# A change to a kernel

A Trainium2 kernel in Tile for eight cores. Each change is traced through the code before it is run; then its result is given, and at the end why.

## The inputs

From the reference program:

~~~python
kernel_name = 'mk_perceiver_d1_seqx_r4_216559'
~~~

The reference program's inputs, by name, type and shape, before any split over the cores:

~~~text
x: bfloat16 [1, 256, 512]
ctx_512: bfloat16 [1, 4096, 128]
L0_xattn_Wq: bfloat16 [2048, 512]
L0_xattn_w_kc_q: bfloat16 [16, 128, 384]
L0_xattn_w_kc_kv: bfloat16 [16, 128, 128]
L0_xattn_W_qr: bfloat16 [16, 384, 64]
L0_xattn_W_kr: bfloat16 [16, 128, 64]
L0_xattn_Wo: bfloat16 [512, 2048]
L0_attn_ln_w: bfloat16 [512]
L0_attn_ln_b: bfloat16 [512]
L0_attn_W_in: bfloat16 [512, 1536]
L0_attn_W_out: bfloat16 [512, 512]
L0_ffn_w1: bfloat16 [1408, 512]
L0_ffn_w2: bfloat16 [512, 1408]
L0_ffn_w3: bfloat16 [1408, 512]
~~~

## The kernel

This version passes the check below. Parts that the changes do not touch are left out, as marked.

~~~python
from contextlib import ExitStack
import numpy as np
import ml_dtypes
from concourse import mybir
import concourse.bass as bass
from concourse.mybir import AluOpType as A, ActivationFunctionType as AF, AxisListType as AX, EngineType as ET
BF = mybir.dt.bfloat16
F32 = mybir.dt.float32
G8 = [list(range(8))]
ALLAX = ("core_a", "core_b", "hbm")
MAGIC = 12582912.0
EPS = 1e-5
# ... lines 13 to 26 left out
def _tables():
# ... lines 28 to 31 left out
    tok = np.array([2 * p + qt for qt in range(2) for p in range(128)], dtype=np.float64)
# ... lines 33 to 49 left out
    C = np.ones((256, 2, 4, 32))
    C[..., :16] = np.cos(ang)[:, None, None, :]
    S = np.zeros((256, 2, 4, 16))
# ... lines 53 to 55 left out
    C[:, 0] *= sc
    S[:, 0] *= sc
    tab = np.concatenate([C.reshape(256, 256), S.reshape(256, 128)], axis=1)
    rtab = np.zeros((8, 128, 384), np.float32)
    for r in range(8):
        for g in range(4):
            rtab[r, 32 * g:32 * g + 32] = tab[32 * r:32 * r + 32]
    return qtab, kvtab, rtab.astype(np.float32)
def _consts():
    bf = ml_dtypes.bfloat16
    ident = np.eye(128, dtype=np.float32)
    sel = np.zeros((128, 2, 4, 32), np.float32)
    for r in range(8):
        for a in range(16):
            for qt in range(2):
                sel[16 * r + a, qt, :, 2 * a + qt] = 1.0
    i32 = np.tile(np.eye(32, dtype=np.float32), (4, 4))
    bones = np.kron(np.eye(4, dtype=np.float32), np.ones((32, 32), np.float32))
    return np.concatenate([ident, sel.reshape(128, 256), i32, bones], axis=1).astype(bf)
def kernel(tc, ins, outs):
    nc = tc.nc
    V, S, P, T = nc.vector, nc.scalar, nc.gpsimd, nc.tensor
# ... lines 78 to 81 left out
    d_rtab = nc.inline_tensor(rtab_h, name="rtab")
    d_cst = nc.inline_tensor(cst_h, name="cstb")
# ... lines 84 to 95 left out
    w1, w2, w3 = ins["L0_ffn_w1"], ins["L0_ffn_w2"], ins["L0_ffn_w3"]
    out = outs[0]
    def mm(o, l, r, start=True, stop=True):
        return T.matmul(o, lhsT=l, rhs=r, start=start, stop=stop)
    with ExitStack() as stack, tc.sbuf_pool(name="sb", bufs=1) as sb, tc.sbuf_pool(name="wk", bufs=1) as wk, tc.manual_schedule():
# ... lines 101 to 103 left out
        cst = sb.tile([128, 640], BF, name="cst")
        wqn = sb.tile([128, 2, 512], BF, name="wqn")
        wkr = sb.tile([128, 2, 64], BF, name="wkr")
        wkcq_t = sb.tile([128, 2, 384], BF, name="wkcq_t")
        qtab = sb.tile([128, 3, 2, 256], BF, name="qtab")
        wqr = sb.tile([128, 3, 2, 64], BF, name="wqr")
        wkv_t = sb.tile([128, 2, 128], BF, name="wkv_t")
        wo_t = sb.tile([128, 4, 256], BF, name="wo_t")
        xr4 = sb.tile([128, 512], BF, name="xr4")
        rtab = sb.tile([128, 384], F32, name="rtab")
# ... lines 114 to 121 stand in the diff
        pid = nc.sync.partition_id()
        S.dma_start(out=kv[:], in_=ctx[0].rearrange("(p j) d -> p j d", j=4))
        S.dma_start(out=cst[:, 0:128], in_=d_cst[:, 0:128])
        nc.sync.dma_start(out=kvt[:].rearrange("p s j d -> p s (j d)"), in_=d_kvtab[bass.ds(pid, 1), :, :].rearrange("o p (s f) -> p (o s) f", s=2))
        nc.sync.dma_start(out=wqn[:], in_=Wq.rearrange("(h k) d -> k h d", h=2))
        nc.sync.dma_start(out=wkr[:], in_=Wkr.rearrange("h d r -> d h r"))
        for h in range(2):
            nc.sync.dma_start(out=wqr[:, :, h, :], in_=Wqr[h].rearrange("(c p) r -> p c r", p=128))
        nc.sync.dma_start(out=wkcq_t[:], in_=wkcq.rearrange("h k q -> k h q"))
        nc.sync.dma_start(out=qtab[:], in_=d_qtab[:, :].rearrange("p (c s f) -> p c s f", c=3, s=2))
        ident = cst[:, 0:128]
# ... lines 133 to 152 stand in the diff
        KT = [sb.tile([128, 8, 256], BF, name=f"KT{i}") for i in range(2)]
        xc = sb.tile([128, 2, 512], BF, name="xc")
        hT = sb.tile([128, 4, 2, 128], BF, name="hT")
        wqT = sb.tile([128, 4, 2, 128], BF, name="wqT")
        qkT = sb.tile([128, 2, 256], BF, name="qkT")
        wqrT = sb.tile([128, 576], BF, name="wqrT")
        wkrT = sb.tile([128, 128], BF, name="wkrT")
        Wt = sb.tile([128, 2, 2, 3, 128], BF, name="Wt")
        RS = sb.tile([128, 256], F32, name="RS")
        D2 = sb.tile([128, 2, 128], F32, name="D2")
# ... lines 163 to 177 stand in the diff
        lwT = sb.tile([128, 8], F32, name="lwT")
        brep = sb.tile([128, 4, 32], BF, name="brep")
        xcL = sb.tile([128, 128], F32, name="xcL")
        xcN = sb.tile([32, 512], BF, name="xcN")
        mux = sb.tile([128, 2], F32, name="mux")
        ctxN = sb.tile([128, 4, 128], BF, name="ctxN")
        ctxT = sb.tile([128, 4, 128], BF, name="ctxT")
        rden = sb.tile([128, 2, 2], F32, name="rden")
        recv = sb.tile([128, 2, 514], BF, name="recv")
        wsr = sb.tile([128, 8, 4], F32, name="wsr")
        KTR = sb.tile([128, 8, 128], BF, name="KTR")
        VR = sb.tile([128, 8, 128], BF, name="VR")
        fr = sb.tile([32, 8, 512], BF, name="fr")
        cc = stack.enter_context(tc.collective(
            replica_groups=G8, sems=13,
            shared_outs=[KT[0][:], KT[1][:], KV[0][:], KV[1][:], wsr[:], Q1[:], Q3[:], recv[:], KTR[:], VR[:], Q2[:], fr[:]]))
# ... lines 194 to 198 left out
        px_ = stack.enter_context(tc.psum_pool(name="px", bufs=1))
        def X(shape, dt, nm):
            return px_.tile(shape, dt, name=nm, tag="X", bufs=2)
        def OA(shape, dt, nm):
            return px_.tile(shape, dt, name=nm, tag="OA", bufs=1)
        def OB(shape, dt, nm):
            return px_.tile(shape, dt, name=nm, tag="OB", bufs=1)
        def dummy(scr, n, cols=256):
            for _ in range(n):
                mm(scr[:, 0:cols], warm[:, 0:128], warm[:, 0:cols])
        with tc.psum_pool(name="ps", bufs=1) as ps:
            def SS(nm):
                return ps.tile([128, 2, 512], F32, name=nm, tag="S", bufs=2)
            def SB(nm):
                return ps.tile([128, 2, 1024], BF, name=nm, tag="S", bufs=2)
            scr = OA([128, 512], F32, "scr")
            dummy(scr, 8, 512)
# ... lines 216 to 219 left out
            jx = wk.tile([128, 512], BF, name="jx")
            vv = wk.tile([128, 2], F32, name="vv")
            rs = wk.tile([128, 2], F32, name="rs")
            S.copy(jx[:, 0:2], warm[:, 0:2])
            S.activation(jx[:], xt[:, 1, :], AF.Copy, accum_out=sx[:, 0:1])
            V.bn_stats(st[:], xt[:, 0, :])
            V.bn_aggr(mv[:], st[:])
            V.tensor_scalar(mu_1[:], sx[:, 0:1], 1.0 / 512.0, None, A.mult)
            V.tensor_scalar(xc[:, 0, :], xt[:, 0, :], mv[:, 0:1], None, A.subtract)
            V.tensor_scalar(xc[:, 1, :], xt[:, 1, :], mu_1[:], None, A.subtract)
            S.activation(jx[:], xc[:, 1, :], AF.Square, accum_out=sx[:, 1:2])
# ... lines 231 to 233 left out
            V.tensor_tensor(t1[:], kv[:], kvt[:, 0], A.mult)
            V.tensor_tensor(t2[:, :, 0:64], kv[:, :, 64:128], kvt[:, 1, :, 0:64], A.mult)
            V.tensor_tensor(t2[:, :, 64:128], kv[:, :, 0:64], kvt[:, 1, :, 64:128], A.mult)
            ph = [SB("ph"), SB("ph")]
            for i in range(2):
                for c in range(4):
                    T.transpose(ph[i][:, 0, c * 128:(c + 1) * 128], xc[:, i, c * 128:(c + 1) * 128], ident)
            S.copy(hT[:, :, 0, :], ph[0][:, 0, 0:512].rearrange("p (c k) -> p c k", c=4))
            V.tensor_copy(hT[:, :, 1, :], ph[1][:, 0, 0:512].rearrange("p (c k) -> p c k", c=4))
            V.tensor_tensor(kf, t1[:], t2[:], A.add)
            V.tensor_scalar(vv[:, 0:1], mv[:, 1:2], EPS, None, A.add)
            V.tensor_scalar(vv[:, 1:2], sx[:, 1:2], 1.0 / 512.0, EPS, A.mult, A.add)
            P.tensor_tensor(rs[:], vv[:], mhalf[:], A.pow)
            for i in range(2):
                P.tensor_scalar(D2[:, i, :], ident, rs[:, i:i + 1], None, A.mult)
            pw = [OB([128, 512], BF, "pw0"), X([128, 512], BF, "pw1")]
            for h in range(2):
                for c in range(4):
                    T.transpose(pw[h][:, c * 128:(c + 1) * 128], wqn[:, h, c * 128:(c + 1) * 128], ident)
            S.copy(wqT[:, :, 0, :], pw[0][:].rearrange("p (c k) -> p c k", c=4))
            V.tensor_copy(wqT[:, :, 1, :], pw[1][:].rearrange("p (c k) -> p c k", c=4))
            ptr = X([128, 512], BF, "ptr")
            for j in range(4):
                T.transpose(ptr[:, j * 128:(j + 1) * 128], kvr[:, j, 0:128], ident)
            S.copy(kvTa[:], ptr[:, 0:256])
            anchor = S.copy(kvTb[:], ptr[:, 256:512])
# ... lines 260 to 267 left out
            pr = X([128, 512], BF, "pr")
            for c in range(3):
                T.transpose(pr[:, c * 128:(c + 1) * 128], wqr[:, c].rearrange("p h r -> p (h r)"), ident)
            T.transpose(pr[:, 384:512], wkr[:].rearrange("p h r -> p (h r)"), ident)
# ... lines 272 to 275 left out
            for h in range(2):
                for c in range(4):
                    mm(pq[h][:, 0, 0:256], wqT[:, c, h, :], hT[:, c, :, :], start=(c == 0), stop=(c == 3))
            V.tensor_copy(qkT[:, 0, :], pq[0][:, 0, 0:256])
            S.copy(qkT[:, 1, :], pq[1][:, 0, 0:256])
            def wtil(v, tiles):
                for c in range(3):
                    for h in range(2):
                        mm(tiles[h][:, c * 128:(c + 1) * 128], wqrT[64 * h:64 * h + 64, 192 * v + 128 * c:192 * v + 128 * c + 128], wkrT[64 * h:64 * h + 64, :])
            qcs = []
            def qbig(c):
                pb = SS("pb")
                for h in range(2):
                    mm(pb[:, 0, h * 256:(h + 1) * 256], wkcq_t[:, h, c * 128:(c + 1) * 128], qkT[:, h, :])
                qb = wk.tile([128, 2, 256], BF, name="qb", bufs=3)
                S.copy(qb[:].rearrange("p h q -> p (h q)"), pb[:, 0, :])
                qc = wk.tile([128, 2, 2, 256], BF, name="qc", bufs=3)
                for v in range(2):
                    eng = P if (c, v) == (0, 1) else V
                    eng.tensor_tensor(qc[:, v], qb[:], qtab[:, c, v:v + 1, :].broadcast_to([128, 2, 256]), A.mult)
                qcs.append(qc)
            pwt = [OB([128, 384], F32, "pwt0"), X([128, 384], F32, "pwt1")]
# ... lines 298 to 300 left out
            dummy(scr, 1)
            qbig(0)
            prs = X([128, 256], F32, "prs")
            mm(prs[:], onef[:], D2[:].rearrange("p i f -> p (i f)"))
            qbig(1)
            S.copy(RS[:], prs[:])
            pwt = [OB([128, 384], F32, "pwt2"), X([128, 384], F32, "pwt3")]
            wtil(1, pwt)
            qbig(2)
            for h in range(2):
                S.copy(Wt[:, h, 1].rearrange("p c d -> p (c d)"), pwt[h][:])
            dummy(scr, 5)
            pqt = [X([128, 256], F32, "pqt0"), OB([128, 256], F32, "pqt1")]
            order = [(0, 0), (1, 0), (1, 1), (2, 0), (2, 1), (0, 1)]
            for c, v in order:
                for h in range(2):
                    mm(pqt[h][:], Wt[:, h, v, c, :], qcs[c][:, v, h, :], start=(c == 0 and v == 0), stop=(c == 0 and v == 1))
            for h in range(2):
                V.tensor_tensor(qT[:, h, :], pqt[h][:], RS[:], A.mult)
            def later(out_, in_):
# ... lines 321 to 341 stand in the diff
                s_ = SS("s_")
                for l in range(2):
                    mm(s_[:, l, :], KT[t][:, r, l * 128:(l + 1) * 128], qT[:].rearrange("p h q -> p (h q)"))
                pp = wk.tile([128, 2, 512], BF, name="pp", bufs=4)
                S.activation(pp[:], s_[:], AF.Exp)
                return pp
            def av(g, pp):
                t, r = g // 8, g % 8
                for l in range(2):
                    for k in range(4):
                        mm(po[k // 2][:, k % 2, 0:129], pp[:, l, k * 128:(k + 1) * 128],
                           KV[t][:, r, l * 130:l * 130 + 129], start=(g == 0 and l == 0 and k % 2 == 0), stop=(g == 15 and l == 1 and k % 2 == 1))
# ... lines 354 to 361 stand in the diff
            def wsum_b():
                wsum = late["ws"]
                pwx = X([128, 3], F32, "pwx")
                mm(pwx[:], onef[:], wsum[:])
# ... lines 366 to 411 stand in the diff
                n = 128 * ns
                ka = wk.tile([128, 256], F32, name="ka", bufs=2)
                kb = wk.tile([128, 8, 8, 2], F32, name="kb", bufs=2)
                s0 = src[:, o:o + n]
                sv = s0.rearrange("p (s i w) -> p s i w", s=4 * ns, w=2)
                tv = rtab[:, 256 + c0 // 2:256 + c0 // 2 + n // 2].rearrange("p (s i w) -> p s i w", s=4 * ns, w=2)
                V.tensor_tensor(ka[:, 0:n], s0, rtab[:, c0:c0 + n], A.mult)
                V.tensor_tensor(kb[:, 0:4 * ns, :, 0], sv[:, :, 0:8, 1], tv[:, :, :, 0], A.mult)
                V.tensor_tensor(kb[:, 0:4 * ns, :, 1], sv[:, :, 0:8, 0], tv[:, :, :, 1], A.mult)
                kav = ka[:, 0:n].rearrange("p (s f) -> p s f", s=4 * ns)
                if rr is None:
                    dv = dst.rearrange("p (s f) -> p s f", s=4 * ns)
                    V.tensor_tensor(dv[:, :, 0:16], kav[:, :, 0:16], kb[:, 0:4 * ns].rearrange("p s i w -> p s (i w)"), A.add)
                    V.tensor_copy(dv[:, :, 16:32], kav[:, :, 16:32])
                else:
                    V.tensor_tensor(kav[:, :, 0:16], kav[:, :, 0:16], kb[:, 0:4 * ns].rearrange("p s i w -> p s (i w)"), A.add)
                    V.scalar_tensor_tensor(dst, ka[:, 0:n], rr, bias, A.mult, A.add)
            def win_a():
                pl = X([128, 8], BF, "pl")
                T.transpose(pl[:], lr[:], ident[0:8, 0:8])
                V.tensor_copy(lwT[:], pl[:])
                V.tensor_copy(brep[:], lwT[:, 4:8].unsqueeze(2).broadcast_to([128, 4, 32]))
            def win_b():
                pbw = X([128, 384], F32, "pbw")
                for b in range(4):
                    for g in range(4):
                        mm(pbw[32 * g:32 * g + 32, :], brep[:, b, :],
# ... lines 439 to 446 stand in the diff
                V.bn_stats(st2[:], xr4[:])
                V.bn_aggr(mux[:], st2[:])
                for c in range(4):
                    sl = slice(32 * c, 32 * c + 32)
                    V.tensor_scalar(xcL[sl, :], xr4[sl, c * 128:(c + 1) * 128], mux[sl, 0:1], None, A.subtract)
# ... lines 452 to 458 stand in the diff
                V.tensor_scalar(nmw[:], sm[:], 1.0 / 512.0, None, A.mult)
                V.tensor_copy(wom[:], nmw[:])
                for b in range(4):
                    V.tensor_scalar(wop[:, b, :], wout[:, b, :], nmw[:, b:b + 1], None, A.subtract)
            def wsum_r():
# ... lines 464 to 474 stand in the diff
                    pps.append(scores(g + 2))
                av(g, pps[g])
                for f in sides.get(g, []):
                    f()
# ... lines 479 to 503 stand in the diff
            for j in range(4):
                T.transpose(px[:, j * 128:(j + 1) * 128], qo[:, j * 176:j * 176 + 128], ident)
            for j in range(4):
                T.transpose(px2[:, j * 128:(j + 1) * 128], qo[:, j * 176 + 128:j * 176 + 176], ident)
            S.copy(sA[:], px[:])
            S.copy(sB[:], px2[:])
        with tc.psum_pool(name="pt", bufs=1, reuse_waits="tile") as pt:
            def B(tag, shape, dt, nm):
                return pt.tile(shape, dt, name=nm, tag=tag, bufs=1)
# ... lines 513 to 533 stand in the diff
            v2 = wk.tile([128, 2], F32, name="v2")
            rr = sb.tile([128, 2], F32, name="rr")
# ... lines 536 to 542 stand in the diff
                for b in range(4):
                    for g in range(4):
                        mm(dst[32 * g:32 * g + 32, :], YT[:, b, :],
                           wp[:, b, s * 512 + g * 128:s * 512 + g * 128 + 128], start=(b == 0), stop=(b == 3))
            kf2 = wk.tile([128, 128], BF, name="kf2")
            rope(pK, 128, kf2[:], 1, rr[:, 0:1], bwr[:, 128:256], 0)
# ... lines 549 to 561 stand in the diff
            wait(9, VR[:])
            wait(5, Q1[:])
            wait(6, Q3[:])
            wait(10, Q2[:, 0:8, :])
            wait(11, Q2[:, 8:11, :])
            xrc = sb.tile([128, 128], F32, name="xrc")
            xrh = sb.tile([128, 128], BF, name="xrh")
            xrl = sb.tile([128, 128], BF, name="xrl")
# ... lines 570 to 600 stand in the diff
                    T.transpose(pP[hh % 2][:, hh // 2, i, :], Pn[:, hh, i * 128:(i + 1) * 128], ident)
                if hh % 2 == 0:
                    V.tensor_copy(PTs[:, hh], pP[0][:, hh // 2])
                else:
                    S.copy(PTs[:, hh], pP[1][:, hh // 2])
            rd = wk.tile([128, 4], F32, name="rd")
            V.reciprocal(rd[:], den[:])
            Dq = wk.tile([128, 4, 32], BF, name="Dq")
            V.tensor_tensor(Dq[:], i32x4[:, 0:32].unsqueeze(1).broadcast_to([128, 4, 32]), rd[:].unsqueeze(2).broadcast_to([128, 4, 32]), A.mult)
            pC = B("C", [128, 128], F32, "pC")
            pRD = LT("pRD")
            mm(pRD[:, 0:128], bones, Dq[:].rearrange("p h q -> p (h q)"))
            RDs = wk.tile([128, 128], F32, name="RDs")
            V.tensor_copy(RDs[:], pRD[:, 0:128])
            for hh in range(4):
                for i in range(2):
                    for g in range(4):
                        mm(pC[32 * g:32 * g + 32, 32 * hh:32 * hh + 32], VR[:, 2 * g + i, 32 * hh:32 * hh + 32], PTs[:, hh, i, 32 * g:32 * g + 32], start=(i == 0), stop=(i == 1))
            c2T = wk.tile([128, 4, 32], BF, name="c2T")
            V.tensor_tensor(c2T[:].rearrange("p h q -> p (h q)"), pC[:], RDs[:], A.mult)
# ... lines 621 to 642 stand in the diff
            V.tensor_scalar(tq[:], x2c[:], rc[:], 127.0, A.mult, A.mult)
            xq = wk.tile([128, 128], BF, name="xq")
# ... lines 645 to 664 stand in the diff
            V.tensor_scalar(hsa[:], sab[:, 0:1], 0.5, None, A.mult)
            kk = wk.tile([128, 1], F32, name="kk")
            V.tensor_tensor(kk[:], hsa[:], sab[:, 1:2], A.mult)
# ... lines 668 to 709 stand in the diff
            fo = sb.tile([128, 128], BF, name="fo")
            V.scalar_tensor_tensor(fo[:], pO[:, 0:128], sh[:], x2f[:], A.mult, A.add)
            send(12, fr[:].rearrange("t r (c f) -> t r c f", c=4), fo[:], repeat="R (c t) f -> S t R c f", sizes={"c": 4})
            wait(12, fr[:])
            nc.sync.dma_start(out=out[0].rearrange("(r t) f -> t r f", r=8), in_=fr[:])
~~~

## The check

Each version is built for the chip and then run in the instruction-level simulator with its race detector on. The run must end, and the outputs must be finite and agree with the reference within bounds. A version can fail by a data race, a semaphore race, a deadlock, NaN or inf, wrong values, a read of memory that it has not written, or a refusal by the build. The simulator fills memory that was never written with NaN and refuses most reads of bytes that still belong to an earlier tile. Tile gives a tile its slot at its first write; tiles of one tag take their slots in the order in which the code first writes them, while other ready work may be reordered; a deadlock over slots is found when the kernel is built. The race detector takes semaphore waits and drains, with what follows from them, as order. Queue order serves between TensorE's matmuls and transposes, except in the row-tile case below; on another engine it does not order a compute instruction's write after an earlier compute instruction's read, whatever the distance. It also counts as data races, when nothing orders them, two engines on one PSUM bank and 32-partition quadrant, reads included; two matmuls from different row tiles of one tiling mode into one bank and quadrant; and two Pool instructions in which different Q7 cores both read or both write the same 16 partitions, the cores being counted from each operand's start partition. A wait on an engine's compute instruction covers its earlier compute instructions. Most reads of SBUF or PSUM bytes last written under another tensor's name are refused, padding included.

## Change 1, to the kernel above

~~~diff
--- before.py
+++ after.py
@@ -114,8 +114,8 @@
         win = sb.tile([128, 4, 1536], BF, name="win")
         wout = sb.tile([128, 4, 512], BF, name="wout")
         lr = sb.tile([8, 128], BF, name="lr")
-        w1n = sb.tile([88, 2, 512], BF, name="w1n")
-        w3n = sb.tile([88, 2, 512], BF, name="w3n")
+        w1n = sb.tile([128, 6, 128], BF, name="w1n")
+        w3n = sb.tile([128, 6, 128], BF, name="w3n")
         w2n = sb.tile([128, 4, 176], BF, name="w2n")
         late = {}
         nc.sync.dma_start(out=xt[:], in_=x[0].rearrange("(p i) d -> p i d", i=2))
@@ -133,20 +133,27 @@
         sel4 = cst[:, 128:384].rearrange("p (q c t) -> p q (c t)", q=2, c=4)
         i32x4 = cst[:, 384:512]
         bones = cst[:, 512:640]
+        c512 = sb.tile([128, 1], BF, name="c512")
+        V.memset(c512[:], 1.0 / 512.0)
+        wmf = sb.tile([128, 2], F32, name="wmf")
+        wmb = sb.tile([128, 2], BF, name="wmb")
         warm = sb.tile([128, 512], BF, name="warm")
         V.memset(warm[:], 0.0)
         onef = sb.tile([128, 128], F32, name="onef")
         V.memset(onef[:], 1.0)
         mhalf = sb.tile([128, 2], F32, name="mhalf")
         V.memset(mhalf[:], -0.5)
+        magc = sb.tile([128, 1], F32, name="magc")
+        V.memset(magc[:], MAGIC)
         wst = sb.tile([128, 4], F32, name="wst")
         V.memset(wst[:], 0.0)
         kvr = sb.tile([128, 4, 130], BF, name="kvr")
         V.memset(kvr[:, :, 128:130], 1.0)
         par = sb.tile([128, 2, 514], BF, name="par")
         V.memset(par[:, :, 513:514], 0.0)
-        qbd = sb.tile([128, 4, 4, 32], BF, name="qbd")
-        P.memset(qbd[:], 0.0)
+        P.memset(w1n[:, 5, :], 0.0)
+        P.memset(w3n[:, 5, :], 0.0)
+        P4 = sb.tile([128, 128], F32, name="P4")
         kvTa = sb.tile([128, 256], BF, name="kvTa")
         kvTb = sb.tile([128, 256], BF, name="kvTb")
         KV = [sb.tile([128, 8, 260], BF, name=f"KV{i}") for i in range(2)]
@@ -163,15 +170,15 @@
         qT = sb.tile([128, 2, 256], BF, name="qT")
         M = sb.tile([128, 2, 512], BF, name="M")
         Mm = sb.tile([128, 2], BF, name="Mm")
-        Q1 = sb.tile([128, 8, 4, 176], BF, name="Q1")
-        Q3 = sb.tile([128, 8, 4, 176], BF, name="Q3")
+        Q1 = sb.tile([128, 8, 4, 192], BF, name="Q1")
+        Q3 = sb.tile([128, 8, 4, 192], BF, name="Q3")
         Q2 = sb.tile([128, 11, 512], BF, name="Q2")
-        sn1 = sb.tile([128, 704], BF, name="sn1")
-        sn3 = sb.tile([128, 704], BF, name="sn3")
+        sn1 = sb.tile([128, 768], BF, name="sn1")
+        sn3 = sb.tile([128, 768], BF, name="sn3")
         sA = sb.tile([128, 512], BF, name="sA")
         sB = sb.tile([48, 512], BF, name="sB")
         swb = sb.tile([128, 3], F32, name="swb")
-        wp = win
+        wp = sb.tile([128, 4, 1536], BF, name="wp")
         wop = sb.tile([128, 4, 512], BF, name="wop")
         wom = sb.tile([128, 4], BF, name="wom")
         bwr = sb.tile([128, 384], F32, name="bwr")
@@ -321,21 +328,23 @@
                 i = nc.sync.dma_start(out=out_, in_=in_)
                 tc.add_manual_dep(i.ins, anchor.ins.name, SYNC, reason="after kv")
                 return i
-            later(w1n[:], w1.rearrange("(i p) d -> p i d", p=88))
-            later(w3n[:], w3.rearrange("(i p) d -> p i d", p=88))
+            for wn, w in ((w1n, w1), (w3n, w3)):
+                for c in range(4):
+                    later(wn[32 * c:32 * c + 32, 0:5, :], w[0:160, c * 128:(c + 1) * 128].rearrange("(k h) f -> h k f", h=32))
+                    later(wn[32 * c:32 * c + 16, 5, :], w[160:176, c * 128:(c + 1) * 128])
             later(w2n[:], w2.rearrange("(j p) c -> p j c", p=128))
+            for c in range(4):
+                later(xr4[32 * c:32 * c + 32, :], x[0, bass.ds(pid * 32, 32), :])
             later(wo_t[:], Wo.rearrange("(j p) c -> p j c", p=128))
             later(wkv_t[:], wkckv.rearrange("h k d -> k h d"))
             later(lr[0:4, :].rearrange("q (c f) -> q c f", c=4), lnw.rearrange("(c q f) -> q c f", c=4, q=4))
             later(lr[4:8, :].rearrange("q (c f) -> q c f", c=4), lnb.rearrange("(c q f) -> q c f", c=4, q=4))
-            later(cst[:, 128:640], d_cst[:, 128:640])
-            later(rtab[:], d_rtab[bass.ds(pid, 1), :, :].rearrange("o p f -> (o p) f"))
-            for c in range(4):
-                later(xr4[32 * c:32 * c + 32, :], x[0, bass.ds(pid * 32, 32), :])
             for g in range(4):
                 later(wout[32 * g:32 * g + 32], Wout[128 * g:128 * g + 128, :].rearrange("(hh dh) f -> dh hh f", dh=32))
+            later(cst[:, 128:640], d_cst[:, 128:640])
             for c in range(4):
                 later(win[32 * c:32 * c + 32], Win[128 * c:128 * c + 128, :].rearrange("(b f) n -> f b n", b=4))
+            later(rtab[:], d_rtab[bass.ds(pid, 1), :, :].rearrange("o p f -> (o p) f"))
             po = [OA([128, 2, 256], F32, "poA"), OB([128, 2, 256], F32, "poB")]
             def scores(g):
                 t, r = g // 8, g % 8
@@ -354,8 +363,8 @@
             thp = wk.tile([128, 3], F32, name="thp")
             thn = wk.tile([128, 3], F32, name="thn")
             def wsum_a():
-                V.tensor_reduce(wst[0:88, 0:1], w1n[:].rearrange("p i d -> p (i d)"), AX.X, A.add, apply_absolute_value=True)
-                V.tensor_reduce(wst[0:88, 1:2], w3n[:].rearrange("p i d -> p (i d)"), AX.X, A.add, apply_absolute_value=True)
+                V.tensor_reduce(wst[:, 0:1], w1n[:].rearrange("p i d -> p (i d)"), AX.X, A.add, apply_absolute_value=True)
+                V.tensor_reduce(wst[:, 1:2], w3n[:].rearrange("p i d -> p (i d)"), AX.X, A.add, apply_absolute_value=True)
                 V.tensor_reduce(wst[:, 2:3], w2n[:].rearrange("p j c -> p (j c)"), AX.X, A.add, apply_absolute_value=True)
                 send(4, wsr[:], wst[:], repeat="R p f -> S p R f")
                 wait(4, wsr[:])
@@ -366,46 +375,44 @@
                 V.tensor_scalar(swb[:], pwx[:], 1.0 / (1408.0 * 512.0), EPS, A.mult, A.max)
                 V.tensor_scalar(thp[:], swb[:], 0.5, None, A.mult)
                 V.tensor_scalar(thn[:], swb[:], -0.5, None, A.mult)
+            def M_m():
+                pwm = X([128, 2], F32, "pwm")
+                for h in range(2):
+                    for j in range(4):
+                        mm(pwm[:, h:h + 1], wo_t[:, j, h * 128:(h + 1) * 128], c512[:], start=(j == 0), stop=(j == 3))
+                V.tensor_copy(wmf[:], pwm[:])
+                V.tensor_copy(wmb[:], wmf[:])
             def M_a(h):
                 pw_ = X([128, 512], BF, "pw_")
                 for j in range(4):
                     T.transpose(pw_[:, j * 128:(j + 1) * 128], wo_t[:, j, h * 128:(h + 1) * 128], ident)
                 woT = wk.tile([128, 512], BF, name="woT", bufs=2)
-                V.tensor_copy(woT[:], pw_[:])
+                V.tensor_scalar(woT[:], pw_[:], wmf[:, h:h + 1], None, A.subtract)
                 late["woT", h] = woT
             def M_b(h):
                 pm = X([128, 512], F32, "pm")
                 mm(pm[:], wkv_t[:, h, :], late["woT", h][:])
-                mf = wk.tile([128, 512], F32, name="mf")
-                ms_ = wk.tile([128, 2], F32, name="ms_", bufs=2)
-                S.activation(mf[:], pm[:], AF.Copy, accum_out=ms_[:, 0:1])
-                V.tensor_scalar(ms_[:, 1:2], ms_[:, 0:1], 1.0 / 512.0, None, A.mult)
-                V.tensor_copy(Mm[:, h:h + 1], ms_[:, 1:2])
-                V.tensor_scalar(M[:, h, :], mf[:], ms_[:, 1:2], None, A.subtract)
-            def quant(wn, k, np_, perm):
+                if h:
+                    V.tensor_copy(M[:, h, :], pm[:])
+                else:
+                    S.copy(M[:, h, :], pm[:])
+            def M_c():
+                pmm = X([128, 2], F32, "pmm")
+                for h in range(2):
+                    mm(pmm[:, h:h + 1], wkv_t[:, h, :], wmb[:, h:h + 1])
+                V.tensor_copy(Mm[:], pmm[:])
+            def quant(wn, k):
                 n = wn.shape[1] * wn.shape[2]
                 wf = wn[:].rearrange("p i d -> p (i d)")
-                qa = wk.tile([128, 1024], BF, name="qa", bufs=1)
-                qb2 = wk.tile([128, 1024], BF, name="qb2", bufs=1)
-                V.tensor_scalar(qa[0:np_, 0:n], wf, thp[0:np_, k:k + 1], None, A.is_gt)
-                V.tensor_scalar(qb2[0:np_, 0:n], wf, thn[0:np_, k:k + 1], None, A.is_lt)
-                qo = wk.tile([128, 1024], BF, name="qo", bufs=2)
-                if perm:
-                    for i in range(2):
-                        q_, a_, b_ = (t[0:np_, i * 512:(i + 1) * 512] for t in (qo, qa, qb2))
-                        V.tensor_tensor(q_.rearrange("p (b c f) -> p c b f", c=4, b=4), a_.rearrange("p (c b f) -> p c b f", c=4, b=4),
-                                        b_.rearrange("p (c b f) -> p c b f", c=4, b=4), A.subtract)
-                else:
-                    V.tensor_tensor(qo[0:np_, 0:n], qa[0:np_, 0:n], qb2[0:np_, 0:n], A.subtract)
+                qa = wk.tile([128, 768], BF, name="qa", bufs=1)
+                qb2 = wk.tile([128, 768], BF, name="qb2", bufs=1)
+                V.tensor_scalar(qa[:, 0:n], wf, thp[:, k:k + 1], None, A.is_gt)
+                V.tensor_scalar(qb2[:, 0:n], wf, thn[:, k:k + 1], None, A.is_lt)
+                qo = wk.tile([128, 768], BF, name="qo", bufs=2)
+                V.tensor_tensor(qo[:, 0:n], qa[:, 0:n], qb2[:, 0:n], A.subtract)
                 late["qo", k] = qo
             def q13(k, sn, Qd, sem):
-                qo = late["qo", k]
-                px = X([128, 4, 176], BF, "px")
-                for i in range(2):
-                    for b in range(4):
-                        T.transpose(px[:, b, 88 * i:88 * i + 88],
-                                    qo[0:88, i * 512 + b * 128:i * 512 + (b + 1) * 128], ident[0:88, 0:88])
-                V.tensor_copy(sn[:], px[:].rearrange("p c f -> p (c f)"))
+                V.transpose(sn[:].rearrange("p (b k t) -> p k b t", b=4, k=6), late["qo", k][:].rearrange("p (k b f) -> p k b f", k=6, b=4))
                 send(sem, Qd[:].rearrange("p r b f -> p r (b f)"), sn[:], repeat="R p f -> S p R f")
             def rope(src, c0, dst, ns, rr=None, bias=None, o=None):
                 o = c0 if o is None else o
@@ -439,8 +446,10 @@
                            win[:, b, :].rearrange("p (s g f) -> p s g f", s=3, g=4)[:, :, g, :], start=(b == 0), stop=(b == 3))
                 rope(pbw, 0, bwr[:, 0:256], 2)
                 V.tensor_copy(bwr[:, 256:384], pbw[:, 256:384])
-            def win_c():
-                for b in range(4):
+            def win_c(b):
+                if b == 3:
+                    S.activation(wp[:, b, :], win[:, b, :], AF.Copy, scale=lwT[:, b:b + 1])
+                else:
                     V.tensor_scalar(wp[:, b, :], win[:, b, :], lwT[:, b:b + 1], None, A.mult)
             def side_x():
                 st2 = wk.tile([128, 6], F32, name="st2")
@@ -452,7 +461,7 @@
                 V.tensor_scalar(xcN[:], xr4[0:32, :], mux[0:32, 0:1], None, A.subtract)
             def side_wout():
                 sm = wk.tile([128, 4], F32, name="sm_")
-                jk = wk.tile([128, 512], BF, name="jk")
+                jk = jx
                 for b in range(4):
                     V.tensor_scalar(jk[:], wout[:, b, :], 0.0, 0.0, A.add, A.add, accum_out=sm[:, b:b + 1])
                 nmw = wk.tile([128, 4], F32, name="nmw")
@@ -464,11 +473,11 @@
                 wsum = wk.tile([128, 3], F32, name="wsum")
                 V.tensor_reduce(wsum[:], wsr[:, :, 0:3].rearrange("p r f -> p f r"), AX.X, A.add)
                 late["ws"] = wsum
-            sides = {2: [wsum_a, side_x], 4: [lambda: M_a(0), lambda: M_a(1), wsum_r], 5: [lambda: M_b(0), lambda: M_b(1)],
-                     7: [wsum_b, lambda: quant(w1n, 0, 88, True)], 8: [win_a],
-                     10: [lambda: q13(0, sn1, Q1, 5), lambda: quant(w3n, 1, 88, True)],
-                     11: [side_wout], 13: [lambda: q13(1, sn3, Q3, 6)],
-                     14: [win_b], 15: [win_c]}
+            sides = {2: [wsum_a, side_x, lambda: P.tensor_copy(P4[:], i32x4)], 4: [M_m], 5: [lambda: M_a(0), lambda: M_a(1), wsum_r],
+                     6: [wsum_b, lambda: quant(w1n, 0), lambda: q13(0, sn1, Q1, 5)],
+                     8: [lambda: M_b(0), lambda: M_b(1), M_c, lambda: quant(w3n, 1), lambda: q13(1, sn3, Q3, 6)],
+                     10: [win_a], 11: [side_wout],
+                     13: [lambda: win_c(0), lambda: win_c(1), lambda: win_c(2)]}
             pps = [scores(0), scores(1)]
             for g in range(16):
                 if g + 2 < 16:
@@ -479,25 +488,29 @@
             for h in range(2):
                 V.reciprocal(rden[:, h, :], po[h][:, :, 128])
             for qt in range(2):
-                S.activation(ctxN[:, qt, :], po[0][:, qt, 0:128], AF.Copy, scale=rden[:, 0, qt:qt + 1])
-                V.tensor_scalar(ctxN[:, 2 + qt, :], po[1][:, qt, 0:128], rden[:, 1, qt:qt + 1], None, A.mult)
-            pct = X([128, 512], BF, "pct")
-            for k in (0, 2, 1, 3):
-                T.transpose(pct[:, k * 128:(k + 1) * 128], ctxN[:, k, :], ident)
-            V.tensor_copy(ctxT[:].rearrange("p k d -> p (k d)"), pct[:])
+                S.activation(ctxN[:, 2 * qt, :], po[0][:, qt, 0:128], AF.Copy, scale=rden[:, 0, qt:qt + 1])
+                V.tensor_scalar(ctxN[:, 2 * qt + 1, :], po[1][:, qt, 0:128], rden[:, 1, qt:qt + 1], None, A.mult)
+            pct = [X([128, 256], BF, "pct0"), X([128, 256], BF, "pct1")]
+            for qt in range(2):
+                for h in range(2):
+                    T.transpose(pct[qt][:, h * 128:(h + 1) * 128], ctxN[:, 2 * qt + h, :], ident)
+            V.tensor_copy(ctxT[:, 0:2, :].rearrange("p k d -> p (k d)"), pct[0][:])
+            S.copy(ctxT[:, 2:4, :].rearrange("p k d -> p (k d)"), pct[1][:])
             pM = [SS("pM0"), SS("pM1")]
             pmn = X([128, 2], F32, "pmn")
             for qt in range(2):
                 for h in range(2):
-                    mm(pM[qt][:, 0, :], ctxT[:, 2 * h + qt, :], M[:, h, :], start=(h == 0), stop=(h == 1))
+                    mm(pM[qt][:, 0, :], ctxT[:, 2 * qt + h, :], M[:, h, :], start=(h == 0), stop=(h == 1))
                 for h in range(2):
-                    mm(pmn[:, qt:qt + 1], ctxT[:, 2 * h + qt, :], Mm[:, h:h + 1], start=(h == 0), stop=(h == 1))
-            S.copy(par[:, 0, 0:512], pM[0][:, 0, :])
-            V.tensor_copy(par[:, 1, 0:512], pM[1][:, 0, :])
+                    mm(pmn[:, qt:qt + 1], ctxT[:, 2 * qt + h, :], Mm[:, h:h + 1], start=(h == 0), stop=(h == 1))
+            V.tensor_copy(par[:, 0, 0:512], pM[0][:, 0, :])
+            S.copy(par[:, 1, 0:512], pM[1][:, 0, :])
             V.tensor_copy(par[:, :, 512], pmn[:])
             send(7, recv[:], par[:], rearrange="R (S a) q f -> S (R a) q f")
             wait(7, recv[:])
-            quant(w2n, 2, 128, False)
+            win_c(3)
+            win_b()
+            quant(w2n, 2)
             qo = late["qo", 2]
             px = OB([128, 512], BF, "pxa")
             px2 = X([48, 512], BF, "pxb")
@@ -513,21 +526,22 @@
             def LT(nm):
                 return X([128, 130], F32, nm)
             scr = B("D", [128, 512], F32, "scr2")
-            dummy(scr, 14)
             L1 = LT("L1")
             R1 = OA([128, 512], F32, "R1")
+            for qt in range(2):
+                mm(L1[:, 128:129], sel4[:, qt, :], recv[:, qt, 512:513], start=(qt == 0), stop=(qt == 1))
             for c in range(4):
                 for qt in range(2):
                     mm(L1[32 * c:32 * c + 32, 0:128], sel4[:, qt, 0:32], recv[:, qt, c * 128:(c + 1) * 128], start=(qt == 0), stop=(qt == 1))
             for qt in range(2):
                 mm(R1[:], sel4[:, qt, :], recv[:, qt, 0:512], start=(qt == 0), stop=False)
             mm(R1[:], i32x4[0:32, :], xcN[:], start=False, stop=True)
-            for qt in range(2):
-                mm(L1[:, 128:129], sel4[:, qt, :], recv[:, qt, 512:513], start=(qt == 0), stop=(qt == 1))
             Yb = wk.tile([128, 128], BF, name="Yb")
             V.tensor_tensor(Yb[:], L1[:, 0:128], xcL[:], A.add)
             YT = wk.tile([128, 4, 32], BF, name="YT")
             V.transpose(YT[:].rearrange("p b t -> p (b t)"), Yb[:])
+            L1s = wk.tile([128, 130], F32, name="L1s")
+            S.copy(L1s[:, 0:129], L1[:, 0:129])
             jq = wk.tile([128, 512], BF, name="jq")
             ss1 = wk.tile([128, 1], F32, name="ss1")
             S.activation(jq[:], R1[:], AF.Square, accum_out=ss1[:])
@@ -536,7 +550,6 @@
             V.tensor_scalar(v2[:, 0:1], ss1[:], (1.0 + EPS) / 512.0, EPS * EPS, A.mult, A.add)
             V.tensor_scalar(v2[:, 1:2], ss1[:], 1.0 / 512.0, EPS, A.mult, A.add)
             P.tensor_tensor(rr[:], v2[:], mhalf[:], A.pow)
-            dummy(scr, 3)
             pK = OB([128, 128], F32, "pK")
             pVQ = B("A", [128, 2, 128], F32, "pVQ")
             for s, dst in ((1, pK[:]), (2, pVQ[:, 1, :]), (0, pVQ[:, 0, :])):
@@ -549,13 +562,15 @@
             KTs = sb.tile([128, 128], BF, name="KTs")
             V.transpose(KTs[:], kf2[:])
             Vs = sb.tile([128, 128], BF, name="Vs")
-            V.scalar_tensor_tensor(Vs[:], pVQ[:, 1, :], rr[:, 0:1], bwr[:, 256:384], A.mult, A.add)
+            Vf = wk.tile([128, 128], F32, name="Vf")
+            S.activation(Vf[:], pVQ[:, 1, :], AF.Copy, scale=rr[:, 0:1])
+            P.tensor_tensor(Vs[:], Vf[:], bwr[:, 256:384], A.add)
             send(8, KTR[:], KTs[:], repeat="R p f -> S p R f")
             send(9, VR[:], Vs[:], repeat="R (u a) f -> S (R a) u f", sizes={"a": 16})
             qf = wk.tile([128, 128], BF, name="qf")
             rope(pVQ[:, 0, :], 0, qf[:], 1, rr[:, 0:1], bwr[:, 0:128], 0)
-            for g in range(4):
-                V.transpose(qbd[32 * g:32 * g + 32, :, g, :], qf[32 * g:32 * g + 32, :].rearrange("p (h t) -> p h t", h=4))
+            qTs = wk.tile([128, 128], BF, name="qTs")
+            V.transpose(qTs[:], qf[:])
             send(10, Q2[:, 0:8, :], sA[:], repeat="R (u a) f -> S (R a) u f", sizes={"a": 16})
             send(11, Q2[:, 8:11, :], sB[:], repeat="R (u a) f -> S (R a) u f", sizes={"a": 16})
             wait(8, KTR[:])
@@ -570,31 +585,31 @@
             rx1 = wk.tile([128, 1], F32, name="rx1")
             x1c = wk.tile([128, 128], F32, name="x1c")
             mu1 = wk.tile([128, 1], F32, name="mu1")
-            V.tensor_tensor(x1c[:], L1[:, 0:128], xcL[:], A.add)
-            V.tensor_tensor(mu1[:], L1[:, 128:129], mux[:, 0:1], A.add)
+            P.tensor_tensor(x1c[:], L1s[:, 0:128], xcL[:], A.add)
+            P.tensor_tensor(mu1[:], L1s[:, 128:129], mux[:, 0:1], A.add)
             P.tensor_scalar(rx1[:], rr[:, 1:2], 1.0, None, A.add)
             P.tensor_scalar(xrc[:], x1c[:], rx1[:], None, A.mult)
             P.tensor_copy(xrh[:], xrc[:])
             P.tensor_tensor(xrl[:], xrc[:], xrh[:], A.subtract)
-            dummy(scr, 14)
+            dummy(scr, 4)
+            R2 = [B("A", [128, 256], F32, "R2a"), B("D", [128, 256], F32, "R2b")]
+            for c in range(4):
+                for lh in range(2):
+                    for ch in range(4):
+                        mm(R2[c // 2][32 * ch:32 * ch + 32, (c % 2) * 128:(c % 2) * 128 + 128], ident[:, 32 * c:32 * c + 32], (xrh, xrl)[lh][:],
+                           start=(c % 2 == 0 and lh == 0), stop=False)
             nm = wk.tile([128, 4], F32, name="nm")
             den = wk.tile([128, 4], F32, name="den")
             Pn = wk.tile([128, 4, 256], BF, name="Pn")
             pS = [B("B", [128, 256], F32, "pS0"), B("C", [128, 256], F32, "pS1"), OB([128, 256], F32, "pS2"), OA([128, 256], F32, "pS3")]
             for hh in range(4):
-                mm(pS[hh][:].rearrange("p (r t) -> p r t", r=8), qbd[:, hh, :, :].rearrange("p g t -> p (g t)"),
-                   KTR[:, :, 32 * hh:32 * hh + 32])
+                for g in range(4):
+                    sl = slice(32 * g, 32 * g + 32)
+                    mm(pS[hh][sl, :].rearrange("p (r t) -> p r t", r=8), qTs[sl, 32 * hh:32 * hh + 32], KTR[sl, :, 32 * hh:32 * hh + 32])
             for hh in range(4):
                 V.tensor_reduce(nm[:, hh:hh + 1], pS[hh][:], AX.X, A.max, negate=True)
                 S.activation(Pn[:, hh, :].rearrange("p (i r a) -> p r i a", i=2, r=8), pS[hh][:].rearrange("p (r i a) -> p r i a", r=8, i=2), AF.Exp, bias=nm[:, hh:hh + 1], accum_out=den[:, hh:hh + 1])
             PTs = wk.tile([128, 4, 2, 128], BF, name="PTs")
-            dummy(scr, 6)
-            R2 = B("A", [128, 512], F32, "R2")
-            for c in range(4):
-                for ch in range(4):
-                    mm(R2[32 * ch:32 * ch + 32, c * 128:(c + 1) * 128], ident[:, 32 * c:32 * c + 32], xrh[:], start=(c == 0), stop=False)
-                for ch in range(4):
-                    mm(R2[32 * ch:32 * ch + 32, c * 128:(c + 1) * 128], ident[:, 32 * c:32 * c + 32], xrl[:], start=False, stop=False)
             pP = [X([128, 2, 2, 128], BF, "pP0"), B("B", [128, 2, 2, 128], BF, "pP1")]
             for hh in range(4):
                 for i in range(2):
@@ -621,22 +636,25 @@
             L2 = LT("L2")
             for hh in range(4):
                 for c in range(4):
-                    mm(R2[32 * c:32 * c + 32, :], c2T[:, hh, :], wop[:, hh, :], start=False, stop=(hh == 3))
+                    mm(L2[32 * c:32 * c + 32, 128:129], c2T[:, hh, :], wom[:, hh:hh + 1], start=(hh == 0), stop=(hh == 3))
             for hh in range(4):
                 for c in range(4):
                     mm(L2[32 * c:32 * c + 32, 0:128], c2T[:, hh, :], wop[:, hh, c * 128:(c + 1) * 128], start=(hh == 0), stop=(hh == 3))
-            for hh in range(4):
-                for c in range(4):
-                    mm(L2[32 * c:32 * c + 32, 128:129], c2T[:, hh, :], wom[:, hh:hh + 1], start=(hh == 0), stop=(hh == 3))
-            amx = wk.tile([128, 1], F32, name="amx")
-            V.tensor_reduce(amx[:], R2[:], AX.X, A.max, apply_absolute_value=True)
-            jq2 = wk.tile([128, 512], BF, name="jq2")
-            ss2 = wk.tile([128, 1], F32, name="ss2")
-            S.activation(jq2[:], R2[:], AF.Square, accum_out=ss2[:])
+            for w in range(2):
+                for hh in range(4):
+                    for c in range(4):
+                        mm(R2[w][32 * c:32 * c + 32, :], c2T[:, hh, :], wop[:, hh, w * 256:(w + 1) * 256], start=False, stop=(hh == 3))
             x2c = wk.tile([128, 128], F32, name="x2c")
             V.tensor_tensor(x2c[:], L2[:, 0:128], xrc[:], A.add)
+            amx = wk.tile([128, 2], F32, name="amx")
+            ss2 = wk.tile([128, 2], F32, name="ss2")
+            jq2 = wk.tile([128, 512], BF, name="jq2")
+            for w in range(2):
+                V.tensor_reduce(amx[:, w:w + 1], R2[w][:], AX.X, A.max, apply_absolute_value=True)
+            for w in range(2):
+                S.activation(jq2[:, w * 256:(w + 1) * 256], R2[w][:], AF.Square, accum_out=ss2[:, w:w + 1])
             am_ = wk.tile([128, 1], F32, name="am_")
-            V.tensor_scalar(am_[:], amx[:], EPS * EPS ** 0.5, None, A.max)
+            V.tensor_scalar(am_[:], amx[:, 0:1], amx[:, 1:2], EPS * EPS ** 0.5, A.max, A.max)
             rc = wk.tile([128, 1], F32, name="rc")
             V.reciprocal(rc[:], am_[:])
             tq = wk.tile([128, 128], F32, name="tq")
@@ -645,20 +663,24 @@
             V.tensor_scalar(xq[:], tq[:], MAGIC, MAGIC, A.add, A.subtract)
             xqT = wk.tile([128, 4, 32], BF, name="xqT")
             V.transpose(xqT[:].rearrange("p b t -> p (b t)"), xq[:])
-            dummy(scr, 8)
+            vs2 = wk.tile([128, 1], F32, name="vs2")
+            V.tensor_scalar(vs2[:], ss2[:, 0:1], ss2[:, 1:2], 1.0 / 512.0, A.add, A.mult)
+            vs3 = wk.tile([128, 1], F32, name="vs3")
+            V.tensor_scalar(vs3[:], vs2[:], EPS, None, A.add)
+            rs2 = wk.tile([128, 1], F32, name="rs2")
+            P.tensor_tensor(rs2[:], vs3[:], mhalf[:, 0:1], A.pow)
+            scr = OA([128, 512], F32, "scr3")
+            dummy(scr, 6)
             pB = OB([128, 352], F32, "pB")
-            pA = OA([128, 352], F32, "pA")
-            for pz, Qz in ((pB, Q3), (pA, Q1)):
+            pA = [OA([128, 192], F32, "pA0"), B("B", [128, 160], F32, "pA1")]
+            UU = ((0, 6), (6, 11))
+            for pz, Qz, u0, u1 in ((pB, Q3, 0, 11), (pA[0], Q1, 0, 6), (pA[1], Q1, 6, 11)):
                 for b in range(4):
                     for g in range(4):
-                        mm(pz[32 * g:32 * g + 32, :].rearrange("p (u s a) -> p u s a", u=11, s=2), xqT[:, b, :],
-                           Qz[:, 2 * g:2 * g + 2, b, :].rearrange("p s (u a) -> p u s a", a=16), start=(b == 0), stop=(b == 3))
-            vs2 = wk.tile([128, 1], F32, name="vs2")
-            V.tensor_scalar(vs2[:], ss2[:], 1.0 / 512.0, EPS, A.mult, A.add)
-            rs2 = wk.tile([128, 1], F32, name="rs2")
-            P.tensor_tensor(rs2[:], vs2[:], mhalf[:, 0:1], A.pow)
+                        mm(pz[32 * g:32 * g + 32, :].rearrange("p (u s a) -> p u s a", u=u1 - u0, s=2), xqT[:, b, :],
+                           Qz[:, 2 * g:2 * g + 2, b, 16 * u0:16 * u1].rearrange("p s (u a) -> p u s a", a=16), start=(b == 0), stop=(b == 3))
             am1 = wk.tile([128, 1], F32, name="am1")
-            V.tensor_scalar(am1[:], amx[:], rs2[:], EPS, A.mult, A.max)
+            V.tensor_scalar(am1[:], am_[:], rs2[:], EPS, A.mult, A.max)
             sab = wk.tile([128, 2], F32, name="sab")
             V.tensor_scalar(sab[:], swb[:, 0:2], am1[:], 1.0 / 127.0, A.mult, A.mult)
             hsa = wk.tile([128, 1], F32, name="hsa")
@@ -668,42 +690,46 @@
             mu2 = wk.tile([128, 1], F32, name="mu2")
             V.tensor_tensor(mu2[:], mu1[:], L2[:, 128:129], A.add)
             x2f = wk.tile([128, 128], F32, name="x2f")
-            V.tensor_scalar(x2f[:], x2c[:], mu2[:], None, A.add)
+            P.tensor_scalar(x2f[:], x2c[:], mu2[:], None, A.add)
             pBs = wk.tile([128, 352], F32, name="pBs")
             S.copy(pBs[:], pB[:])
             th = wk.tile([128, 352], F32, name="th")
-            S.activation(th[:], pA[:], AF.Tanh, scale=hsa[:])
             ab = wk.tile([128, 352], F32, name="ab")
-            V.tensor_tensor(ab[:], pA[:], pBs[:], A.mult)
             ub = wk.tile([128, 352], F32, name="ub")
-            V.scalar_tensor_tensor(ub[:], th[:], 1.0, ab[:], A.add, A.mult)
-            ah = wk.tile([128, 1], F32, name="ah")
-            V.tensor_reduce(ah[:], ub[:], AX.X, A.max, apply_absolute_value=True)
-            m4 = wk.tile([32, 4], F32, name="m4")
-            for g in range(4):
-                V.tensor_copy(m4[:, g:g + 1], ah[32 * g:32 * g + 32, :])
-            mx = wk.tile([32, 1], F32, name="mx")
-            V.tensor_reduce(mx[:], m4[:], AX.X, A.max)
-            km = wk.tile([32, 1], F32, name="km")
-            V.tensor_scalar(km[:], mx[:], kk[0:32, :], EPS, A.mult, A.max)
-            rk = wk.tile([32, 1], F32, name="rk")
+            ah = wk.tile([128, 2], F32, name="ah")
+            for w, (u0, u1) in enumerate(UU):
+                sl = slice(32 * u0, 32 * u1)
+                S.activation(th[:, sl], pA[w][:], AF.Tanh, scale=hsa[:])
+                V.tensor_tensor(ab[:, sl], pA[w][:], pBs[:, sl], A.mult)
+                V.scalar_tensor_tensor(ub[:, sl], th[:, sl], 1.0, ab[:, sl], A.add, A.mult)
+                V.tensor_reduce(ah[:, w:w + 1], ub[:, sl], AX.X, A.max, apply_absolute_value=True)
+            ah4 = wk.tile([128, 2, 4], F32, name="ah4")
+            V.tensor_tensor(ah4[:], ah[:].unsqueeze(2).broadcast_to([128, 2, 4]),
+                            bones.rearrange("p (g t) -> p g t", g=4)[:, :, 0].unsqueeze(1).broadcast_to([128, 2, 4]), A.mult)
+            pmx = B("C", [128, 8], F32, "pmx")
+            mm(pmx[:], P4[:], ah4[:].rearrange("p w g -> p (w g)"))
+            mx = wk.tile([128, 1], F32, name="mx")
+            V.tensor_reduce(mx[:], pmx[:], AX.X, A.max)
+            km = wk.tile([128, 1], F32, name="km")
+            V.tensor_scalar(km[:], mx[:], kk[:], EPS, A.mult, A.max)
+            rk = wk.tile([128, 1], F32, name="rk")
             V.reciprocal(rk[:], km[:])
             s2 = wk.tile([128, 1], F32, name="s2")
-            for g in range(4):
-                V.tensor_scalar(s2[32 * g:32 * g + 32, :], rk[:], kk[0:32, :], 127.0, A.mult, A.mult)
+            V.tensor_scalar(s2[:], rk[:], kk[:], 127.0, A.mult, A.mult)
             hqT = wk.tile([128, 11, 32], BF, name="hqT")
             sh = wk.tile([128, 1], F32, name="sh")
-            for g in range(4):
-                P.tensor_scalar(sh[32 * g:32 * g + 32, :], km[:], swb[0:32, 2:3], 1.0 / 127.0, A.mult, A.mult)
+            P.tensor_scalar(sh[:], km[:], swb[:, 2:3], 1.0 / 127.0, A.mult, A.mult)
             pO = LT("pO")
-            dummy(scr, 24)
-            for u0, u1 in ((0, 6), (6, 11)):
-                n = (u1 - u0) * 32
-                tq2 = wk.tile([128, 192], F32, name="tq2", bufs=2)
-                hq = wk.tile([128, 192], BF, name="hq", bufs=2)
-                V.tensor_scalar(tq2[:, 0:n], ub[:, u0 * 32:u1 * 32], s2[:], MAGIC, A.mult, A.add)
-                V.tensor_scalar(hq[:, 0:n], tq2[:, 0:n], MAGIC, None, A.subtract)
-                V.transpose(hqT[:, u0:u1, :].rearrange("p u t -> p (u t)"), hq[:, 0:n])
+            scr = B("D", [128, 512], F32, "scr4")
+            dummy(scr, 10)
+            tq2 = th
+            hq = wk.tile([128, 352], BF, name="hq")
+            V.tensor_scalar(tq2[:, 0:192], ub[:, 0:192], s2[:], MAGIC, A.mult, A.add)
+            S.activation(tq2[:, 192:352], ub[:, 192:352], AF.Identity, bias=magc[:], scale=s2[:])
+            for u0, u1 in UU:
+                sl = slice(32 * u0, 32 * u1)
+                V.tensor_scalar(hq[:, sl], tq2[:, sl], MAGIC, None, A.subtract)
+                V.transpose(hqT[:, u0:u1, :].rearrange("p u t -> p (u t)"), hq[:, sl])
                 for u in range(u0, u1):
                     for c in range(4):
                         mm(pO[32 * c:32 * c + 32, 0:128], hqT[:, u, :], Q2[:, u, c * 128:(c + 1) * 128], start=(u == 0), stop=(u == 10))
~~~

### Trace

1. Hunks in order.
 - w1n/w3n become [128,6,128].
 - New c512, wmf, wmb, magc and P4; qbd is dropped; Pool zeroes block 5 of w1n/w3n.
 - Q1/Q3 rows grow to 192 and sn1/sn3 to 768; wp becomes its own tile.
 - The late loads are reshaped and reordered.
 - wsum_a uses full partitions; M_m and M_c are added, M_a and M_b rewritten.
 - q13 uses a DVE transpose.
 - win_c is split, jk becomes jx, and `sides` is reordered; win_b moves after `wait(7, recv[:])`.
 - ctxN and ctxT are reindexed; pct becomes two X tiles.
 - Tail: L1 order, L1s, Vf, qTs, Pool x1c/mu1; R2 in tags A and D; row-tiled pS; L2 order.
 - Tail, continued: two-column amx and ss2; pA in OA and B; pmx in C; tq2 = th; scr3 in OA, scr4 in D.

2. Do the weight loads fill every byte that is read? For c=0, `wn[0:32, 0:5, :]` takes rows 32k+h, k=0..4, columns 0:128. `wn[0:16, 5, :]` takes rows 160..175. Rows 16..31 of block 5 come from `P.memset(w1n[:, 5, :], 0.0)`. c=3 fills partitions 96..127 likewise. Memset and DMA overlap on the same tile, so Tile orders them. Zeros add nothing to the absolute sum and quantise to 0, since thp > 0 and thn < 0.

3. Does the transpose give the former layout? The input is qo[32c+h, k, b, f] = w[32k+h, 128c+32b+f]. Block transposition, as the Trainium skill's VectorE page gives it (32x32 blocks), yields sn[32c+f, b, 32k+h]. The old px held w[88i+p, 128c+32b+f] at [32c+f, b, 88i+p]. Both index the weight row directly, so columns 0:176 agree; 176:192 are zero and unread, because the largest slice is 16*11 = 176. Both views are [128,6,4,32]. The removed code already wrote a strided transpose output through a multi-dimensional view.

4. M path. pwm[d,h] sums wo_t[p,j,128h+d]/512 over 512 rows, and 1/512 is exact in bf16. Start for h=1 clears the bank's bits after h=0 has finished, and the data stays. woT[d,n] minus wmf[d,h] is centred over n, so M is centred; Mm = wkv_t.T @ wmb is the mean. An extra bf16 rounding of a small mean is harmless. M_a at g=5 follows M_m at g=4, and M_b and M_c run at g=8; woT has two slots for two tiles.

5. Name order: `late["ws"]` is set by wsum_r at g=5 and read by wsum_b at g=6. qo has two slots: qo0 is consumed by q13 at 6, qo1 at 8, qo2 after wait 7. win_a at 10 precedes win_c at 13, and win_c(3) and win_b after it. wp blocks 0..3 are all written before the YT matmuls. win_b reads win, which nothing overwrites now.

6. Context: ctxN index 2*qt+h, pct[qt] column h, ctxT 2*qt+h and M[:,h] agree. X order is pct0, pct1, pmn, pbw, pxb, L1, pP0, pRD, L2, pO, with two slots. pmn needs pct0's copy, which depends only on transposes ahead of it; pRD needs L1's readers (Yb, L1s), which are early. No cycle appears.

7. Other tags. OA: poA, R1, pS3, scr3, pA0. OB: poB, pxa, pK, pS2, pB. A: pVQ, R2a. B: pS0, pP1, pA1. C: pS1, pC, pmx. D: scr2, R2b, scr4. scr2 is first written by `dummy(scr, 4)` and never after R2b; each later dummy uses a rebound scr. R2a waits for Vf and the q rope, both of which run before the scores anyway. Every list follows code order on TensorE.

8. L1 and L2 put the mean column first, then columns 0:128 with new starts. The finished column loses only its bits. For R2, c=0, lh=0 starts each quadrant ch; lh=1 adds; c=1 finds clear bits at 128:256 and overwrites, then adds. c=2 does the same in R2b. The wop matmuls come with start=False on set bits over all 256 columns and add.

9. Do the row-tiled scores collide? For g, lhsT is qTs[32g.., 32hh..] and the output quadrant is g. Row tile g writes only quadrant g of bank pS[hh], so no two row tiles share a bank and quadrant. Each bank's earlier user was read by V or S first, and the reuse waits on that. qTs[32g+d, 32hh+t] = qf[32g+t, 32hh+d] equals the old diagonal block.

10. Pool additions: the memsets of w1n and w3n, P4, x1c, mu1, Vs and x2f all start at partition 0 with SBUF operands, and L1s and Vf are the SBUF copies of PSUM (Vf scaled by rr). So the cores keep to their own partitions. L1 is read by V and by S, a same-bank pair that Tile serialises.

11. FFN: pA0 has 6*2*16 = 192 columns, pA1 160, matching ub slices 0:192 and 192:352. P4[p,m] is 1 where p and m agree modulo 32, and bones[p,32g] picks group g, so pmx[m,w,g] = ah[32g+m%32, w]. The maximum over 8 is the old maximum, now on all partitions. kk is equal across groups because R2 repeats its rows. tq2 overwriting th is the same tile, so its reads are tracked. Identity with magc gives ub*s2+MAGIC.

12. Space: growth is dominated by wp at 12288, and the total looks near 208 KiB (212992). Bytes per partition:
 - Inputs xt, kv, kvt as bf16: 5120. cst to rtab 14080; win to w2n 21120; warm to P4 with small ones 5376; KV, KT, kvTa/b 17536; xc to M 16768.
 - Q1..Q2 35840; sn and sA/sB 5120; wp, wop 16384; bwr to fr with Mm, swb and wom 20064; tail sb tiles about 1824. Subtotal 159232.
 - wk: jx, pp, qb, qc, woT, qa/qb2, qo, ka, kb 29696; t1, t2 as bf16 2048; tail tiles about 19100; small tiles about 1200. Total about 211300.
 That leaves roughly 1.7 KB. The dtypes of xt, kv, kvt, t1 and t2 are in left-out lines, so this stays open: fp32 t1 and t2 would exceed it by a few hundred bytes.

13. Remaining statistics: am_ takes the maximum of two columns, vs2 = (ss2a+ss2b)/512, and vs3 adds EPS. These are the old formulas, and am1 from am_ differs only at the tiny floor.

14. Weighing: the riskiest new access is the row-tiled pS write, closed by `pS[hh][sl, :]` using the same g for row and quadrant. The only unclosed place is space, where a refusal by the build is possible but not shown by the printed lines. The forecast is a pass, with H as the main alternative.

Verdict before the run: it passes the check (chance of passing: 73 in 100).

### Result

The version passed the check.

## Why change 1 passed

A near version deadlocked:

~~~text
concourse.bass_interp.DeadlockException: Deadlock detected!
Tile pA0_1136 (needed by I-1154, InstMatmult from kernel.py::99) is waiting for a slot of tag 'OA' of pool 'px' (bufs=1); all of that tag's slots are held by scr3_1128.
If the tiles on a line above must be live at the same time, raise bufs= for their tag or give some of them another tag.
Core 0, ins I-1155, InstMatmult from kernel.py::99 deadlocked waiting for instruction I-1154, InstMatmult from kernel.py::99 to start in instruction I-1155
Core 0, ins I-1156, InstMatmult from kernel.py::99 deadlocked waiting for instruction I-1154, InstMatmult from kernel.py::99 to start in instruction I-1156
[cut]
~~~

From that version to this one:

~~~diff
--- before.py
+++ after.py
@@ -721,4 +721,5 @@
             P.tensor_scalar(sh[:], km[:], swb[:, 2:3], 1.0 / 127.0, A.mult, A.mult)
             pO = LT("pO")
+            scr = B("D", [128, 512], F32, "scr4")
             dummy(scr, 10)
             tq2 = th
~~~

The place that could most easily break is tag `OA`, which has one slot. The change puts a warm-up tile there, `scr = OA([128, 512], F32, "scr3")`, and then `pA0` in the same tag.

Tile gives a tile its slot at its first write. The slot is free for the next tile only after the last access to the earlier one. The name `scr` therefore decides how long `scr3` lives. In this version `dummy(scr, 6)` is its only use and stands before the `pA` matmuls. Before the later `dummy(scr, 10)`, the line `scr = B("D", [128, 512], F32, "scr4")` rebinds the name to tag `D`. There the previous tile, `R2b`, has already been read by the `amx` reduction and the `Square`.

The near version lacks just that line, so its `dummy(scr, 10)` writes `scr3` again, after the `pA0` matmuls in code order. `pA0` then waits for a slot whose release depends on code behind it. The message names this pair: `pA0_1136`, needed by `I-1154`, waits while the `OA` slot is held by `scr3_1128`. `I-1155` and `I-1156` are stuck waiting for `I-1154`. Tile's slot rule decides the case, and the message confirms it.

On a chip. No chip run of this version is shown, and a pass in the simulator leaves that open.

The trace in hindsight. The forecast was right. Step 7 decided it: it lists `OA` as ending in `scr3`, `pA0`, ends `D` in `scr4`, and notes that "each later dummy uses a rebound scr", which is the line the near version lacks. Step 14 ranked the row-tiled `pS` write as the riskiest instead; the simulator pass agrees with step 9 on it. The pass also settles step 12's open doubt: the tiles fit. That sum rested on unprinted dtypes of `xt`, `kv`, `kvt`, `t1` and `t2`, and on estimates for the tail and small tiles, so its remainder of about 1.7 KB is not confirmed.

To carry over. When a change moves a warm-up or scratch PSUM tile into a one-slot tag shared with a later tile, and `tc.manual_schedule()` pins the engine's order, follow the Python name to its last use: every use on the engine that first writes the next tile must precede that write, unless the name is rebound to a tile whose tag is free by then, `bufs=` is raised, or one of the tiles gets another tag.
